# A change to a kernel

A Trainium2 kernel in raw Bass. Each change is traced through the code before it is run; then its result is given, and at the end why.

## The inputs

From the reference program:

~~~python
kernel_name = 'mk_gnn_resnorm_d2_gnn_r8_8beab9'
~~~

The reference program's inputs, by name, type and shape:

~~~text
x: float32 [6250, 128]
src: int32 [100000]
dst: int32 [100000]
edge_attr_16: float32 [100000, 16]
L0_gnn_W1: float32 [272, 128]
L0_gnn_b1: float32 [128]
L0_gnn_W2: float32 [128, 128]
L0_gnn_b2: float32 [128]
L0_gnn_W3: float32 [256, 128]
L0_gnn_b3: float32 [128]
L0_gnn_W4: float32 [128, 128]
L0_gnn_b4: float32 [128]
L1_gnn_eps: float32 []
L1_gnn_W1: float32 [128, 128]
L1_gnn_b1: float32 [128]
L1_gnn_W2: float32 [128, 128]
L1_gnn_b2: float32 [128]
L1_gnn_gamma: float32 [128]
L1_gnn_beta: float32 [128]
~~~

## The kernel

This version passes the check below. Parts that the changes do not touch are left out, as marked.

~~~python
from contextlib import ExitStack
import concourse.bass as bass
from concourse import mybir
ACT = mybir.ActivationFunctionType
ALU = mybir.AluOpType
AX_X = mybir.AxisListType.X
AX_XY = mybir.AxisListType.XY
F32 = mybir.dt.float32
I32 = mybir.dt.int32
ds = bass.ds
P = 128
D = 128
FE = 16
CH = 4
GE = CH * P
W = 64
PW = 2 * W
# ... lines 18 to 20 left out
RING = 8
# ... lines 22 to 25 left out
DW = 288
XW = 256
REL = 512
OCT = 8
EARLY_PART = 2
# ... lines 31 to 37 stand in the diff
LN_EPS = 1e-5
def done(n):
    return n + 1 + START
def landed(n):
    return 16 * (n + 1) + START
def build(nc, x, src, dst, ef, W1, b1, W2, b2, W3, b3, W4, b4, eps, V1, c1, V2, c2, gamma, beta, out):
    N, E = x.shape[0], src.shape[0]
    NG = -(-E // GE)
    NPAIR = NG // 2
    assert NG % 4 == 0 and N % P and NG > P
# ... lines 48 to 54 left out
    LAST_E = E - (NG - 1) * GE
# ... lines 56 to 77 left out
    with ExitStack() as ctx:
        def sb(name, shape, dt=F32):
            return ctx.enter_context(nc.sbuf_tensor(name, shape, dt))
        def sem(name):
            return ctx.enter_context(nc.semaphore(name))
        counters = {}
        def counter(name, engine):
            counters.setdefault(engine, []).append(sem(name))
            return counters[engine][-1]
        ident = sb("ident", [P, P])
# ... lines 88 to 94 left out
        wab = sb("wab", [P, 2 * D])
        wef = sb("wef", [P, D])
        own_rows = sb("own_rows", [P, P // FE])
# ... lines 98 to 101 left out
        cdeg = sb("cdeg", [P, D])
# ... lines 103 to 118 left out
        src_col = sb("src_col", [P, NG * CH], I32)
# ... lines 120 to 140 left out
        chunk_bases = sb("chunk_bases", [1, NCH], I32)
        dst_of = sb("dst_of", [P, NCH])
        even_odd = sb("even_odd", [P, 2])
        no_dst = sb("no_dst", [W, GE - LAST_E], I32)
        bases = sb("bases", [1, NPAIR, 4], I32)
        node_col = sb("node_col", [P, NPAIR])
        xT = sb("xT", [P, NPAD])
        S = sb("S", [P, NPAD])
        T = sb("T", [P, NPAD])
        x_rows = T[:, :].rearrange("p (t d) -> p t d", d=D)
# ... lines 151 to 156 stand in the diff
        dst_bc = sb("dst_bc", [P, 2, GE], I32)
        terms_l = sb("terms_l", [P, 2, 2, CH, P])
        terms_r = sb("terms_r", [P, 2, 2, CH, D])
# ... lines 160 to 163 left out
        msg = sb("msg", [P, 4, CH * D])
# ... lines 165 to 176 left out
        bank = [ctx.enter_context(nc.psum_tensor(f"bank{i}", [P, 512], F32)) for i in range(8)]
# ... lines 178 to 193 left out
        near_early = xs[:, :, :, :].rearrange("p u (c w) d -> p u c w d", w=2)
        hot_early = xTs[:, :, :].rearrange("p u (w e) -> p u w e", w=2)
        bc_early = As[:, 0, :, :].rearrange("p (u c) e -> p u (c e)", u=2)
        kept_early = As[:, 1, :, :].rearrange("p (u c) d -> p u c d", u=2)
        dst_early = [rows[:, :, :].rearrange("p a n -> p (a n)")[:, 0:EARLY_PART * DW]
# ... lines 199 to 205 stand in the diff
        x_near = [windows_of(terms_l[:, :, :, :, :].rearrange("p a b c d -> p (a b c d)"), OCT),
                  windows_of(terms_r[:, :, :, :, :].rearrange("p a b c d -> p (a b c d)"), OCT),
                  windows_of(msg[:, :, :].rearrange("p a n -> p (a n)"), OCT),
                  windows_of(xs[:, :, :, :].rearrange("p u t d -> p (u t d)"), OCT // 2) +
                  windows_of(xTs[:, :, :].rearrange("p u n -> p (u n)"), OCT // 2)]
# ... lines 211 to 213 left out
        wef_in = sem("wef_in")
# ... lines 215 to 225 left out
        gathered = [sem(f"gathered_{s}") for s in range(RING)]
# ... lines 227 to 229 left out
        consts = sem("consts")
        iota_kept = sem("iota_kept")
# ... lines 232 to 237 stand in the diff
        OF_SRC, OF_DST = 1, 2
        lo_made = sem("lo_made")
# ... lines 240 to 263 left out
        from_x_turned = sem("from_x_turned")
        from_x_kept = sem("from_x_kept")
# ... lines 266 to 278 left out
        ef_turned = counter("ef_turned", "pe")
        efT_made = counter("efT_made", "act")
# ... lines 281 to 287 stand in the diff
        agg_ps = counter("agg_ps", "pe")
        agg_added = counter("agg_added", "dve")
# ... lines 290 to 358 left out
        def of_pair(lag, body):
            return lag, NPAIR, body
        def of_unit(lag, body):
            def at_even(i, m, q):
                if m % 2 == 0:
                    body(i // 2 if isinstance(i, int) else q * 2 + m // 2)
            return lag, 2 * UNITS, at_even
# ... lines 366 to 399 left out
        def steps(eng, limit, special, *stages):
            total = max(lag + count for lag, count, _ in stages)
            def plain(s):
                for lag, count, body in stages:
                    if 0 <= s - lag < count:
                        body(s - lag, (s - lag) % STEPS, (s - lag) // STEPS)
            def active(t):
                first, last = t * STEPS, t * STEPS + STEPS - 1
                inside = [lag <= first and last - lag < count for lag, count, _ in stages]
                partly = [lag <= last and first - lag < count for lag, count, _ in stages]
                whole = last < limit and inside == partly and not any(first <= s <= last for s in special)
                return inside if whole else None
            t = 0
            while t * STEPS < total:
                end, inside = t, active(t)
                while inside and active(end) == inside:
                    end += 1
                if end - t > 1:
                    with eng.Fori(t, end) as q:
                        for p in range(STEPS):
                            for run, (lag, count, body) in zip(inside, stages):
                                if run:
                                    m = (p - lag) % STEPS
                                    body(q * STEPS + (p - lag), m, q + (p - lag - m) // STEPS)
                    t = end
                else:
                    for s in range(t * STEPS, min(t * STEPS + STEPS, total)):
                        plain(s)
                    t += 1
        def blocks(*stages):
            def sized(body):
                return lambda b, u, t: body(b, u, t, TAIL if b == NB else BT)
            skewed(NB + 1, [(lag, sized(body)) for lag, body in stages])
        def only_at(parts):
            return lambda i, *_: parts[i]() if isinstance(i, int) and i in parts else None
        def at_steps(parts):
            return 0, NPAIR, only_at(parts)
# ... lines 437 to 501 left out
        def in_banks(lag, body):
            return [of_unit_in(0, FIRST_BEFORE, lag, lambda j: body(j, bank[6])),
                    of_unit_in(FIRST_BEFORE, UNITS - 1, lag, lambda j: body(j, bank[2])),
                    of_unit_in(UNITS - 1, UNITS, lag, lambda j: body(j, bank[0]))]
# ... lines 506 to 509 left out
        SORTED = 43
        FIRST_EARLY = SORTED + 2
        FIRST_BEFORE = (FIRST_EARLY + 3 - 8) // 2
        TURNS = (21, 22, 24, 25, 28, 29, 31, 32, 35, 36, 40, 41)
# ... lines 514 to 519 left out
        def load_rows(eng, rows, of, s):
            eng.dma_start(rows[:, 0, :], of[0:P * GE].rearrange("(g e) -> g e", e=GE)).then_inc(s, 16)
            eng.dma_start(rows[0:GT - 1, 1, :],
                          of[P * GE:(NG - 1) * GE].rearrange("(g e) -> g e", e=GE)).then_inc(s, 16)
            eng.dma_start(rows[GT - 1:GT, 1, 0:LAST_E], row(of[(NG - 1) * GE:E])).then_inc(s, 16)
            eng.dma_start(rows[GT - 1:GT, 1, LAST_E:GE], row(of[E - (GE - LAST_E):E])).then_inc(s, 16)
# ... lines 526 to 531 left out
        def _(sp):
            start_counters(sp, "sp")
            def load_block(b, to_in):
# ... lines 535 to 537 left out
                else:
                    sp.wait_ge(consts, 1)
                    sp.dma_start(x_rows[0:LAST_ROWS, NB * BT, :], x[NB * BN:N, :]).then_inc(to_in, 16)
            def store_A(b):
                sp.wait_ge(A_made, done(b))
                rows = x_rows[:, b * BT:min((b + 1) * BT, NT), :]
                if b < NB:
                    sp.dma_start(A_d[b * BN:(b + 1) * BN, :].rearrange("(p t) d -> p t d", t=BT), rows) \
# ... lines 546 to 551 stand in the diff
                    if b == 5:
                        load_rows(sp, src_rows, src, src_in)
# ... lines 554 to 557 left out
            def load_pair(k, m, q):
# ... lines 559 to 561 left out
                for h in range(2):
                    to = dst_bc[(1 - h) * W:(2 - h) * W, u, :]
                    if last and h:
                        sp.dma_start(to[:, 0:LAST_E], row(dst[(NG - 1) * GE:E]).to_broadcast([W, LAST_E])) \
                            .then_inc(dst_bc_in[u], 16)
                        sp.dma_start(to[:, LAST_E:GE], no_dst[:, :]).then_inc(dst_bc_in[u], 16)
# ... lines 568 to 571 left out
                to = ef_s[:, u, :].rearrange("p (h f) -> p h f", h=2)
                if last:
# ... lines 574 to 576 left out
                    sp.dma_start(to[0:LAST_P, 1, :],
                                 ef[e0 + GE:E, :].rearrange("(p j) f -> p (j f)", j=CH)).then_inc(ef_in[u], 16)
# ... lines 579 to 584 left out
            def load_weights():
                for to, of in ((w2[:, :], W2), (w3[:, :, :], W3.rearrange("(h k) n -> k h n", h=2)),
# ... lines 587 to 593 left out
                    sp.dma_start(to, of).then_inc(w_in, 16)
# ... lines 595 to 598 left out
            def load_unit1(n, first, count, slot):
                sp.wait_ge(y_made, done(reused(n, slot)))
                sp.dma_start(x1_rows[:, slot or 0, 0:count, :],
                             x1_d[rows_of(first, count), :].rearrange("(t p) d -> p t d", t=count)) \
                    .then_inc(x1_in[slot or 0], 16)
# ... lines 604 to 625 left out
            def load_early(e, m, q):
# ... lines 627 to 629 left out
                sp.dma_start(bc_early[:, u, :], rel_d[ds(first, EARLY_PART), :].rearrange("c e -> (c e)").unsqueeze(0)
                             .to_broadcast([P, EARLY_PART * P])).then_inc(src_bc_in[u], 16)
                sp.wait_ge(rows_ps, done(e - 2))
                load_windows(first, EARLY_PART, [near_early[:, u, c, :, :] for c in range(EARLY_PART)], x_near_in[u])
            def load_octet(o, m, q):
# ... lines 635 to 637 left out
                sp.dma_start(src_bc[:, u, :], rel_d[first:first + OCT, :].rearrange("c e -> (c e)").unsqueeze(0)
                             .to_broadcast([P, OCT * P])).then_inc(src_bc_in[u], 16)
# ... lines 640 to 666 left out
        def _(pool):
            start_counters(pool, "pool")
            g = nc.gpsimd
            g.memset(ident[:, :], 0.0).then_inc(id_zero, 1)
# ... lines 671 to 682 left out
                   allow_small_or_imprecise_dtypes=True)
            g.memset(x_rows[:, NT - 1, :], 0.0)
            g.memset(misfits[:, :], 0.0)
            g.memset(lo[:, :], 0.0)
            g.memset(dst_col[:, (NG - 1) * CH:], PAD_DST)
            pool.wait_ge(id_zero, 1)
            g.affine_select(out=ident[:, :], in_=ident[:, :], compare_op=ALU.not_equal, fill=1.0, base=0,
# ... lines 690 to 703 stand in the diff
                    g.indirect_dma_start(
                        out=to[:, j * D:(j + 1) * D], out_offset=None, in_=table[0:rows, :],
                        in_offset=bass.IndirectOffsetOnAxis(ap=indices[:, j:j + 1], axis=0)).then_inc(gathered, 16)
            def gather_sources(k, u, t):
# ... lines 708 to 721 stand in the diff
                    pool.wait_ge(cols_sorted, 3)
# ... lines 723 to 729 stand in the diff
                k = FIRST + i
                for h in range(2):
                    g = 2 * i + h
                    if i >= RING // 2:
                        pool.wait_ge(agg_ps, done(i - RING // 2))
                    elif i >= RING // 2 - BRIDGED:
                        pool.wait_ge(octet_ps, done(EARLY + i - RING // 2 + BRIDGED))
                    gather_rows(x1_d, N, g % RING, src_col[:, (2 * k + h) * CH:(2 * k + h + 1) * CH],
                                gathered[g % RING])
# ... lines 739 to 750 left out
            def source_table_stored():
                for u in range(4):
                    pool.wait_ge(A_out[u], 16 * A_BLOCKS[u])
                pool.wait_ge(xT_made, done(RING - 1))
# ... lines 755 to 762 left out
            def any_rows(i):
                pool.wait_ge(any1_staged, done(i))
                pool.nop(nofuse=True)
                gather_rows(x1_d, N, 0, idx[:, 0, 0:CH], any1_x1_in)
            def any_order():
# ... lines 768 to 770 left out
                g.memset(T[:, :], 0.0).then_inc(any_zeroed, 1)
                pool.wait_ge(any_b_out, landed(NT - 1))
# ... lines 773 to 779 stand in the diff
        def _(act):
            start_counters(act, "act")
            a = nc.scalar
            act.dma_start(wab[:, :].rearrange("k (h n) -> k h n", h=2),
                          W1[0:2 * D, :].rearrange("(h k) n -> k h n", h=2)).then_inc(wab_in, 16)
            act.dma_start(b1_bc[:, :], row(b1).to_broadcast([P, D])).then_inc(w_in, 16)
            act.dma_start(wef[:, :], W1[2 * D:2 * D + FE, :].unsqueeze(0)
                          .to_broadcast([P // FE, FE, D])).then_inc(wef_in, 16)
# ... lines 788 to 794 stand in the diff
                a.copy(xT[:, cols(b, BT)].rearrange("d (p t) -> d p t", t=BT),
                       x_kept[b].rearrange("d (t p) -> d p t", t=BT)).then_inc(last_xT_made, 1)
            act.wait_ge(xT_made, done(RING - 1))
            act.wait_ge(last_xT_made, NB - RING)
            act.wait_ge(base_ready, 1)
            def zero_part(s):
                quarter = slice(s * NPAD // STEPS, (s + 1) * NPAD // STEPS)
                n = NPAD // STEPS // 2
                zeros = xt[:, 1, 0:1].unsqueeze(2)
# ... lines 804 to 807 left out
                a.copy(T[0:1, quarter].rearrange("p (h n) -> p h n", h=2),
                       zeros[0:1].to_broadcast([1, 2, n])).then_inc(zeroed, 1)
# ... lines 810 to 816 left out
            def edge_features(k, m, q):
                u = m % 2
                act.wait_ge(ef_turned, done(k))
                act.wait_ge(pre_ps, done(2 * k - 3))
                for h in range(2):
                    r = slice(h * W, (h + 1) * W)
                    a.copy(terms_l[r, u, h, :, :], bank[4][r, 0:P].unsqueeze(1).to_broadcast([W, CH, P]))
                    last = a.copy(terms_r[r, u, 1 - h, :, :], bank[4][r, P:2 * P].unsqueeze(1).to_broadcast([W, CH, P]))
# ... lines 825 to 833 stand in the diff
                act.wait_ge(upd_ps, done(of_run(j, run)))
                act.wait_ge(hnew_ps, done(of_run(j, run) - 1))
                n = tiles(j) * P
                a.activation(hid[:, 0:n], bank[5][:, 0:n], ACT.Silu, bias=b3_col[:, :]).then_inc(hid_made, 1)
# ... lines 838 to 857 left out
            def start_T(j, run=0):
                act.wait_ge(one_eps_made, 1)
                act.wait_ge(x1_turned, done(of_run(j, run)))
                a.activation(T[:, unit_cols(j)], turned_ps[:, 0:tiles(j) * P], ACT.Copy,
                             scale=one_eps[:, :]).then_inc(T_init, 1)
# ... lines 863 to 872 left out
            def hidden1(n, first, count, slot):
                act.wait_ge(z_ps, done(n))
                act.wait_ge(r_ps, done(reused(n, slot)))
                a.activation(hid1[:, slot or 0, 0:count * P], bank[5][:, 0:count * P], ACT.Relu,
                             bias=c1_col[:, :]).then_inc(z_made, 1)
            def store1(n, first, count, slot):
                act.wait_ge(o_made, done(n))
                if ends(first, count):
                    for t, rows in ((0, P), (1, LAST_ROWS)):
                        act.dma_start(out[ds((first + t) * P, rows), :], out_rows[0:rows, slot or 0, t, :]) \
                            .then_inc(o_out[slot or 0], 16)
                else:
                    act.dma_start(out[rows_of(first, count), :].rearrange("(t p) d -> p t d", t=count),
                                  out_rows[:, slot or 0, 0:count, :]).then_inc(o_out[slot or 0], 16)
# ... lines 887 to 897 left out
            def any_messages(i):
                act.wait_ge(any_ef_turned, done(i))
                act.wait_ge(any_pre_ps, done(i - 1))
                a.copy(terms_l[0:W, 0, 0, 0, :], bank[4][0:W, 0:P]).then_inc(any_efT_made, 1)
                act.wait_ge(any_pre_made, done(i))
                act.wait_ge(any_ps, done(i * NT - 1))
                a.activation(msg[:, 0, :], pre[:, :], ACT.Silu).then_inc(any_msg_made, 1)
# ... lines 905 to 909 left out
            steps(act, NPAIR - 2, range(STEPS), at_steps({s: lambda s=s: zero_part(s) for s in range(STEPS)}),
                  of_unit(8, hidden0), of_unit(10, store0), of_unit(11, start_T),
                  of_pair(1, edge_features), of_pair(0, window_x),
                  of_unit(9, lambda j: None if rsqrt_on_pool(j) else std0(j)), of_pair(2, messages(0)),
                  of_early(2, keep_early), of_pair(2, messages(1)))
            either_order(act, ordered1, any_order)
        @block.tensor
        def _(pe):
            start_counters(pe, "pe")
# ... lines 919 to 925 stand in the diff
                        last = nc.tensor.transpose(
                            bank[6 + q][:, j * P:j * P + n],
                            rows_f[0:n, q, :].rearrange("g (p j) -> g j p", j=CH)[:, j, :], ident[0:n, 0:n])
                last.then_inc(rows_turned, 1)
            pe.wait_ge(consts, 1)
            def turn_x(b, u, t, nt):
                x_block_in(pe, b)
                pe.wait_ge(x_kept_made, done(b - 2))
                for j in range(nt):
                    last = nc.tensor.transpose(bank[u][:, j * P:(j + 1) * P], x_rows[:, b * BT + j, :], ident[:, :])
# ... lines 936 to 944 left out
            def spread_bases():
                pe.wait_ge(diag_made, 1)
                mm(bank[5][:, 0:2 * P], ones[:, :], base_diag[:, :, :].rearrange("p q g -> p (q g)"),
                   start=True, stop=True).then_inc(base_turned, 1)
            def sum_misfits():
                pe.wait_ge(misfits_made, 6)
                pe.wait_ge(sums_added, done(SORTED - 4))
                mm(bank[2 + SORTED % 2][0:1, XW:XW + 6], ones[:, 0:1], misfits[:, :],
                   start=True, stop=True).then_inc(misfits_summed, 1)
            blocks((0, turn_x), (1, terms), (0, only_at({
# ... lines 955 to 961 stand in the diff
            pe.wait_ge(last_xT_made, NB - RING)
            def weight_products():
                pe.wait_ge(w_in, 16 * 14)
                nc.tensor.transpose(bank[6][:, 0:D], w2[:, :], ident[:, :]).then_inc(w2_turned, 1)
                pe.wait_ge(w2_ready, 1)
                mm(bank[6][:, D:2 * D], w2t[:, :], w3[:, 1, :], start=True, stop=True)
                mm(bank[6][0:1, 2 * D:3 * D], b2_col[:, :], w3[:, 1, :], start=True, stop=True).then_inc(w23_ps, 1)
                pe.wait_ge(w23_ready, 1)
            def turn_ef(k, m, q):
# ... lines 971 to 976 left out
                mm(bank[4][:, P:2 * P], xw[:, :], wab[:, D:2 * D], start=True, stop=True).then_inc(ef_turned, 1)
            def turn_from_x(k):
                for h in range(2):
                    g = 2 * k + h
                    pe.wait_ge(gathered[g], 16 * CH)
                    for j in range(CH):
                        last = nc.tensor.transpose(bank[5 + h][:, j * P:(j + 1) * P],
                                                   from_x[g][:, j * D:(j + 1) * D], ident[:, :])
                    last.then_inc(from_x_turned, 1)
# ... lines 986 to 992 stand in the diff
            def pre_sums(k, m, q):
                u = m % 2
                pe.wait_ge(efT_made, done(k))
# ... lines 996 to 1010 stand in the diff
                pe.wait_ge(sums_added, done(k - 2))
                for c in range(2 * CH):
                    if c % CH == 0:
                        pe.wait_ge(msg_made, done(2 * k + c // CH))
                    mm(bank[2 + u][:, 0:PW], msg[:, 2 * u + c // CH, c % CH * D:(c % CH + 1) * D], oh[:, u, c, :],
                       start=c == 0, stop=c == 2 * CH - 1)
                mm(bank[2 + u][0:1, PW:2 * PW], deg_col[:, m:m + 1], ident[:, :],
                   start=True, stop=True).then_inc(sums_ps, 1)
            def hidden0(j, turned, run=0):
# ... lines 1020 to 1024 left out
                mm(bank[5][:, 0:n], cdeg[0:1, :], T[0:1, at], start=False, stop=True).then_inc(upd_ps, 1)
# ... lines 1026 to 1035 left out
            def ordered_out0(j, ps):
                pe.wait_ge(sums_added, done(min(2 * j + 4, NPAIR - 1) if isinstance(j, int) else 2 * j + 4))
# ... lines 1038 to 1050 left out
            def keys_to_columns(s, h, run):
                ps = sort_bank(s)
# ... lines 1053 to 1058 left out
            def keys_to_rows(s, h, run):
                ps = sort_bank(s)
# ... lines 1061 to 1066 left out
            def sources_to_chunks(s, h):
                ps = sort_bank(s)
# ... lines 1069 to 1091 left out
            def keys_taken(s, *_):
                if not isinstance(s, int):
                    return
                if s - 1 in TURNS:
                    pe.wait_ge(keys_read, TURNS.index(s - 1) + 1)
                elif s == SORTED + 1:
                    pe.wait_ge(misfits_added, 1)
            def neighbour_sums(k, m, q):
# ... lines 1100 to 1102 left out
                for c in range(2 * CH):
                    s = 2 * m + c // CH
                    if c % CH == 0:
                        pe.wait_ge(gathered[s], 16 * CH * (-(-(NPAIR + BRIDGED - m) // STEPS) + q + 1))
# ... lines 1107 to 1113 left out
            def early_rows(e, m, q):
# ... lines 1115 to 1118 left out
                pe.wait_ge(efT_made, done(min(k, NPAIR - 1) if isinstance(k, int) else k))
# ... lines 1120 to 1147 left out
            def bridge_sums(x):
                pe.wait_ge(dst_hot_made, done(EARLY + x))
                for c in range(OCT):
                    slot = (2 * (NPAIR + x) + c // CH) % RING
                    if c % CH == 0:
                        pe.wait_ge(gathered[slot], 16 * CH * ((NPAIR + x) // STEPS + 1))
# ... lines 1154 to 1192 left out
            def any_dst_term(j):
                pe.wait_ge(any_xw_made, done(j))
                pe.wait_ge(any_b_made, done(j - 1))
                mm(bank[4][:, P:2 * P], xw[:, :], wab[:, D:2 * D], start=True, stop=True).then_inc(any_b_ps, 1)
            def any_pre(i):
                pe.wait_ge(any_ef_in, landed(i))
                pe.wait_ge(any_efT_made, done(i - 1))
                nc.tensor.transpose(bank[4][:, 0:P], ef_s[:, 0, :], ident[:, :]).then_inc(any_ef_turned, 1)
# ... lines 1201 to 1218 left out
            def any_order():
                for x in range(BRIDGED):
                    for h in range(2):
                        pe.wait_ge(gathered[(2 * (NPAIR + x) + h) % RING], 16 * CH * ((NPAIR + x) // STEPS + 1))
                each_tile(pe, any_dst_term)
                pe.wait_ge(any_b_made, done(NT - 1))
                pe.wait_ge(ef_in[0], 16 * (NPAIR // 2 + 1))
                all_groups(pe, any_pre, lambda w, n: any_sums(msg, any_oh_made, any_added, any_ps, n))
                pe.wait_ge(any_added, done(NG * NT - 1))
                all_units0(pe, lambda j, run: hidden0(j, j - 1, run), lambda j, run: out0(j, bank[6], run), lambda j, run: turn_x1(j, j, run))
# ... lines 1229 to 1239 stand in the diff
        @block.vector
        def _(dve):
            start_counters(dve, "dve")
            ve_ = nc.vector
            def cols_of(of, column, last_p):
                dve.wait_ge(rows_turned, of)
                for q, g0, n in ((0, 0, P), (1, P, GT - 1)):
                    ps = bank[6 + q][:, :].rearrange("p (j g) -> p g j", j=CH)
# ... lines 1248 to 1254 left out
            def keep_A(b, u, t, nt):
                dve.wait_ge(ab_ps, done(b))
                ve_.tensor_tensor(x_rows[:, b * BT:b * BT + nt, :],
                                  bank[2 + u][:, 0:nt * D].rearrange("p (t d) -> p t d", d=D),
                                  b1_bc[:, :].unsqueeze(1).to_broadcast([P, nt, D]), ALU.add).then_inc(A_made, 1)
# ... lines 1260 to 1265 left out
            def least_dst():
                dve.wait_ge(rows_prep, OF_DST)
# ... lines 1268 to 1292 left out
            def find_misfits():
                dve.wait_ge(cols_ready, OF_DST)
# ... lines 1295 to 1305 left out
            def relative_dst():
                dve.wait_ge(cols_ready, OF_DST)
# ... lines 1308 to 1316 left out
            ve_.tensor_reduce(own_rows[:, :], ident[:, :].rearrange("p (q f) -> p q f", f=FE), AX_X,
                              ALU.add).then_inc(own_rows_made, 1)
            dve.wait_ge(w_in, 16)
            blocks((1, keep_A), (1, order_xT), (0, only_at({
                4: lambda: to_float(src_rows, src_rows_f, src_in),
                6: lambda: cols_of(OF_SRC, src_col, P).then_inc(cols_ready, 1),
                7: lambda: to_float(dst_rows, dst_rows_f, dst_in), 8: least_dst, 9: diagonals,
# ... lines 1324 to 1330 stand in the diff
                dve.wait_ge(w_in, 16 * 14)
                ve_.tensor_scalar_add(one_eps[:, :], one_eps[:, :], 1.0).then_inc(one_eps_made, 1)
# ... lines 1333 to 1336 left out
                ve_.tensor_copy(cdeg[0:1, :], bank[6][0:1, 2 * D:3 * D]).then_inc(w23_ready, 1)
            dve.wait_ge(iota_kept, 1)
            def one_hots(first, read, made):
                def body(k, m, q):
                    u = m % 2
                    dve.wait_ge(read, done(k - 2))
                    shape = [P, 2 * CH, PW]
                    ve_.tensor_tensor(oh[:, u, :, :], iota_ps.unsqueeze(1).to_broadcast(shape),
                                      dst_rel[:, ds((k + first) * (2 * CH), 2 * CH)].unsqueeze(2).to_broadcast(shape),
                                      ALU.is_equal).then_inc(made, 1)
                return body
            sort_count = [0]
            def keep_from_x(k):
# ... lines 1350 to 1356 stand in the diff
            def sort_wait():
                dve.wait_ge(sort_steps, sort_count[0])
            def find_blocks():
                ve_.tensor_reduce(block_min[:, :], pair_bc[:, 0:FIRST].rearrange("p (b k) -> p b k", b=NBLK), AX_X, ALU.min)
                ve_.tensor_reduce(block_of_row[:, :], ident[0:ROWS, 0:ROWS].rearrange("p (b r) -> p b r", b=NBLK), AX_X,
                                  ALU.add)
                for b in range(3):
                    last = ve_.tensor_reduce(sign[:, b:b + 1], ident[0:ROWS, 0:ROWS]
                                             .rearrange("p (a t c) -> p t a c", t=2, c=1 << b)[:, 0, :, :], AX_XY, ALU.add)
# ... lines 1366 to 1445 left out
            def take_rows(s, h, n, b):
                sort_wait()
                dve.wait_ge(keys_turned, n)
                ve_.tensor_scalar(key_rows[:, h * XW:(h + 1) * XW], bank[2 + s % 2][0:ROWS, XW:2 * XW],
                                  sign[:, b:b + 1], None, ALU.mult).then_inc(keys_read, 1)
# ... lines 1451 to 1495 left out
            def sort_edges(s, *_):
# ... lines 1497 to 1567 left out
            def windows(k, m, q):
# ... lines 1569 to 1571 left out
                dve.wait_ge(pre_ps, done(2 * k - 3))
                dve.wait_ge(sums_ps, done(k - DEEP))
                for h in range(2):
                    r = slice((1 - h) * W, (2 - h) * W)
# ... lines 1576 to 1593 stand in the diff
                                for i in range(3)]
                dve.wait_ge(zeroed, STEPS)
                dve.wait_ge(sums_ps, done(k))
                dve.wait_ge(sums_added, done(k - 1))
                ve_.tensor_tensor(S[:, ds(at, PW)], S[:, ds(at, PW)], bank[2 + u][:, 0:PW], ALU.add)
                ve_.tensor_tensor(T[0:1, ds(at0, W)], T[0:1, ds(at0, W)],
                                  bank[2 + u][0:1, PW + W:2 * PW], ALU.add).then_inc(deg_added, 1)
                dve.wait_ge(deg_added, done(k))
                ve_.tensor_tensor(T[0:1, ds(at1, W)], T[0:1, ds(at1, W)],
                                  bank[2 + u][0:1, PW:PW + W], ALU.add).then_inc(sums_added, 1)
            def add_neighbours(k, m, q):
# ... lines 1605 to 1609 left out
                ve_.tensor_tensor(T[:, ds(at, PW)], T[:, ds(at, PW)], bank[2 + u][:, 0:PW],
                                  ALU.add).then_inc(agg_added, 1)
# ... lines 1612 to 1619 left out
            def add_bridge(x):
# ... lines 1621 to 1624 left out
                ve_.tensor_tensor(T[:, ds(at, DW)], T[:, ds(at, DW)], bank[4 + 2 * x][:, 0:DW],
                                  ALU.add).then_inc(block_added, 1)
            def bridge_hots(x):
                target_hots(dst_hot[:, x, :, :], (EARLY_BLOCKS + x) * BLOCK_OCTETS * OCT, OCT)
            def add_block(o, m, q):
                if o % LATE == LATE - 1:
# ... lines 1631 to 1635 left out
                    ve_.tensor_tensor(T[:, ds(at, DW)], T[:, ds(at, DW)], bank[4][:, 0:DW],
                                      ALU.add).then_inc(block_added, 1)
# ... lines 1638 to 1641 left out
            def target_hots(hot, first, count):
                shape = [P, count, DW]
# ... lines 1644 to 1685 left out
            def rows0(j, ps, run=0):
# ... lines 1687 to 1690 left out
                ve_.scalar_tensor_tensor(out=v[:, t, :], in0=xt[:, t, :], scalar=2.0, in1=every_row(tiles(j), b4_bc),
                                         op0=ALU.mult, op1=ALU.add).then_inc(xb_made, 1)
                dve.wait_ge(xb_made, done(n))
                dve.wait_ge(hnew_ps, done(n))
                ve_.tensor_tensor(v[:, t, :], of_bank(ps, tiles(j)), v[:, t, :], ALU.add).then_inc(v_made, 1)
                stats(n, tiles(j), 0, v, v_made, st_made, mv_made)
            def ordered_norm0(j):
# ... lines 1698 to 1710 left out
            def rows1(n, first, count, slot):
                dve.wait_ge(x1_in[slot or 0], x1_before[slot or 0] + 16 * (turn_of(n, slot) + 1))
                ve_.tensor_tensor(v[:, 0:count, :], x1_rows[:, slot or 0, 0:count, :], every_row(count, c2_bc),
                                  ALU.add).then_inc(rb_made, 1)
                dve.wait_ge(rb_made, done(n))
                dve.wait_ge(r_ps, done(n))
                ve_.tensor_tensor(v[:, 0:count, :], of_bank(bank[6], count), v[:, 0:count, :],
                                  ALU.add).then_inc(r_made, 1)
                stats(n, count, 0, v, r_made, rst_made, rmv_made)
            def norm1(n, first, count, slot):
# ... lines 1721 to 1734 left out
                ve_.scalar_tensor_tensor(out=y[:, 0:count, :], in0=nrm[:, 1, 0:count, :], scalar=0.0,
                                         in1=x1_rows[:, slot or 0, 0:count, :],
                                         op0=ALU.max, op1=ALU.add).then_inc(y_made, 1)
                stats(n, count, 1, y, y_made, yst_made, ymv_made)
            def norm2(n, first, count, slot):
                invert(count, 1, ystd_made, done(n), yinv_made, done(n))
                dve.wait_ge(o_out[slot or 0], stored(reused(n, slot), slot))
# ... lines 1742 to 1756 left out
            def add_tile(w, n, moved, oh_ready, summed, added, layer):
                dve.wait_ge(moved, done(n - 1))
                dve.wait_ge(summed, done(n - 1))
                shape = [P, CH, P]
# ... lines 1761 to 1769 left out
                to = T if layer else S
                ve_.tensor_tensor(to[:, at], to[:, at], bank[2][:, 0:P], ALU.add).then_inc(added, 1)
            def any_terms(i):
# ... lines 1773 to 1776 left out
                ve_.tensor_tensor(pre[:, :], gath[:, 0, :], gath[:, 1, :], ALU.add).then_inc(any_ab_made, 1)
                dve.wait_ge(any_ab_made, done(i))
                dve.wait_ge(any_pre_ps, done(i))
                ve_.tensor_tensor(pre[:, :], bank[0][:, :], pre[:, :], ALU.add).then_inc(any_pre_made, 1)
            def any_order():
# ... lines 1782 to 1784 left out
                all_units0(dve, lambda j, run: rows0(j, bank[6], run), norm0)
                dve.wait_ge(T_init, done(2 * UNITS - 1))
                dve.wait_ge(x1_out, landed(2 * NT - 1))
                all_groups(dve, lambda i: pick(i, any1_moved, any1_copied, any1_staged), lambda w, n: add_tile(
# ... lines 1789 to 1797 stand in the diff
        'L0_gnn_b3', 'L0_gnn_W4', 'L0_gnn_b4', 'L1_gnn_eps', 'L1_gnn_W1', 'L1_gnn_b1', 'L1_gnn_W2', 'L1_gnn_b2',
        'L1_gnn_gamma', 'L1_gnn_beta']
# ... lines 1800 to 1815 left out
~~~

## The check

Each version is built for the chip and then run in the instruction-level simulator with its race detector on. The run must end, and the outputs must be finite and agree with the reference within bounds. A version can fail by a data race, a semaphore race, a deadlock, NaN or inf, wrong values, a read of memory that it has not written, or a refusal by the build. The simulator fills memory that was never written with NaN and refuses most reads of bytes that still belong to an earlier tile.

## Change 1, to the kernel above

~~~diff
--- before.py
+++ after.py
@@ -31,7 +31,7 @@
 EARLY_TILES = 16
 BEHIND = 3
 BRIDGED = 2
-FROM_X = 2
+FROM_X = 4
 LATEST = 5
 ROW_STAGES = [(turn, bit) for turn in range(1, 10) for bit in reversed(range(turn))]
 PAD_DST = -1000.0
@@ -151,6 +151,8 @@
         xs = sb("xs", [P, 2, BT, D])
         xTs = sb("xTs", [P, 2, BN])
         As = sb("As", [P, 2, BT, D])
+        first_src = sb("first_src", [P, 2 * FROM_X, CH], I32)
+        from_x_more = sb("from_x_more", [P, 2 * FROM_X - 4, CH * D])
         idx = sb("idx", [P, 2, CH], I32)
         xw = sb("xw", [P, 2 * W])
         gath = sb("gath", [P, RING, CH * D])
@@ -199,7 +201,8 @@
                      .rearrange("p (c n) -> p c n", c=EARLY_PART) for rows in (src_rows_f, dst_rows_f)]
         rows_early_ps = bank[4][:, 2 * P:4 * P]
         sums_early_ps = bank[6][:, P:P + DW]
-        from_x = [xs[:, h, :, :].rearrange("p t d -> p (t d)") for h in range(2)] + [xTs[:, h, :] for h in range(2)]
+        from_x = [xs[:, h, :, :].rearrange("p t d -> p (t d)") for h in range(2)] + [xTs[:, h, :] for h in range(2)] + \
+            [from_x_more[:, h, :] for h in range(2 * FROM_X - 4)]
         x1_rows = As[:, 0, :, :].rearrange("p (s t) d -> p s t d", s=2)
         hid1 = pre[:, :].rearrange("p (s n) -> p s n", s=2)
         out_rows = dst_rows_f[:, 0, :].rearrange("p (s t d) -> p s t d", s=2, t=2)
@@ -232,6 +235,7 @@
         zeroed = sem("zeroed")
         own_rows_made = sem("own_rows_made")
         wef_ready = sem("wef_ready")
+        first_src_in = sem("first_src_in")
         rows_prep = sem("rows_prep")
         rows_turned = sem("rows_turned")
         cols_ready = sem("cols_ready")
@@ -281,7 +285,6 @@
         pre_ps = counter("pre_ps", "pe")
         msg_made = counter("msg_made", "act")
         sums_ps = counter("sums_ps", "pe")
-        rows_added = counter("rows_added", "dve")
         deg_added = counter("deg_added", "dve")
         sums_added = counter("sums_added", "dve")
         oh1_made = counter("oh1_made", "dve")
@@ -546,6 +549,8 @@
                         .then_inc(A_out[b % 4], 16)
                 else:
                     sp.dma_start(A_d[NB * BN:NPAD, :], rows[:, 0, :]).then_inc(A_out[b % 4], 16)
+            sp.dma_start(first_src[:, :, :], src[0:2 * FROM_X * GE].rearrange("(g p j) -> p g j", p=P, j=CH)) \
+                .then_inc(first_src_in, 16)
             for blocks_of, to_in in zip(X_BLOCKS, x_in):
                 for b in blocks_of:
                     load_block(b, to_in)
@@ -690,14 +695,6 @@
                             pattern=[[-1, P]], channel_multiplier=1).then_inc(consts, 1)
             g.memset(cdeg[:, :], 0.0)
             g.memset(no_dst[:, :], int(PAD_DST))
-            pool.wait_ge(own_rows_made, 1)
-            pool.wait_ge(wef_in, 16)
-            for u in range(2):
-                for h in range(2):
-                    shape = [P, CH, D]
-                    g.tensor_tensor(terms_r[:, u, h, :, :], wef[:, :].unsqueeze(1).to_broadcast(shape),
-                                    own_rows[:, h * CH:(h + 1) * CH].unsqueeze(2).to_broadcast(shape),
-                                    ALU.mult).then_inc(wef_ready, 1)
             def gather_rows(table, rows, slot, indices, gathered, to=None):
                 to = gath[:, slot, :] if to is None else to
                 for j in range(CH):
@@ -708,14 +705,17 @@
                 if k >= NPAIR:
                     gather_bridge(k)
                     return
+                if k == 0:
+                    pool.wait_ge(first_src_in, 16)
                 if k == FROM_X:
+                    pool.wait_ge(cols_ready, OF_SRC)
                     source_table_stored()
                 for g in (2 * k, 2 * k + 1):
                     if k < FROM_X:
-                        gather_rows(x, N, g, src_col[:, g * CH:(g + 1) * CH], gathered[g], from_x[g])
+                        gather_rows(x, N, g, first_src[:, g, :], gathered[g], from_x[g])
                         continue
-                    if g >= RING:
-                        pool.wait_ge(rows_added, done(g - RING))
+                    if g >= 2 * FROM_X + RING:
+                        pool.wait_ge(pre_ps, done(g - RING))
                     gather_rows(A_d, N, g % RING, src_col[:, g * CH:(g + 1) * CH], gathered[g % RING])
             def gather_bridge(k):
                 if k == NPAIR:
@@ -723,7 +723,7 @@
                     pool.wait_ge(x1_made, done(EARLY_TILES))
                 for h in range(2):
                     g = 2 * k + h
-                    pool.wait_ge(rows_added, done(g - RING))
+                    pool.wait_ge(pre_ps, done(g - RING))
                     gather_rows(x1_d, EARLY_TILES * P, g % RING, bridge_rows[:, k - NPAIR, h * CH:(h + 1) * CH],
                                 gathered[g % RING])
             def gather_neighbours(i, u, t):
@@ -773,7 +773,6 @@
                 all_groups(pool, any_terms)
                 pool.wait_ge(x1_out, landed(2 * NT - 1))
                 all_groups(pool, any_rows)
-            pool.wait_ge(cols_ready, OF_SRC)
             skewed(NPAIR + BRIDGED, [(0, gather_sources), (9, rsqrt0_of)])
             either_order(pool, ordered1, any_order)
         @block.scalar
@@ -788,7 +787,16 @@
             def keep_x(b, u, t, nt):
                 act.wait_ge(x_turned, done(b))
                 a.copy(x_kept[b], bank[u][:, 0:nt * P]).then_inc(x_kept_made, 1)
-            blocks((0, keep_x))
+            def edge_weights(u, h):
+                if u == 0 and h == 0:
+                    act.wait_ge(own_rows_made, 1)
+                    act.wait_ge(wef_in, 16)
+                for j in range(CH):
+                    c = h * CH + j
+                    last = a.activation(terms_r[:, u, h, j, :], wef[:, :], ACT.Copy, scale=own_rows[:, c:c + 1])
+                last.then_inc(wef_ready, 1)
+            blocks((0, keep_x), (0, only_at({7 + 2 * u + h: lambda u=u, h=h: edge_weights(u, h)
+                                             for u in range(2) for h in range(2)})))
             act.wait_ge(wef_ready, 4)
             act.wait_ge(x_kept_made, done(NB))
             for b in range(RING, NB):
@@ -825,9 +833,11 @@
                 last.then_inc(efT_made, 1)
             def messages(h):
                 def body(k, m, q):
-                    act.wait_ge(rows_added, done(2 * k + h))
-                    of = msg[:, 2 * (m % 2) + h, :]
-                    a.activation(of, of, ACT.Silu).then_inc(msg_made, 1)
+                    g = 2 * k + h
+                    act.wait_ge(pre_ps, done(g))
+                    act.wait_ge(sums_ps, done(k - 2))
+                    a.activation(msg[:, 2 * (m % 2) + h, :], bank[h][:, :],
+                                 ACT.Silu).then_inc(msg_made, 1)
                 return body
             def hidden0(j, run=0):
                 act.wait_ge(w_in, 16 * 14)
@@ -919,7 +929,7 @@
             mm = nc.tensor.matmul
             def turn_rows(rows_f, of):
                 pe.wait_ge(rows_prep, of)
-                if of > OF_SRC:
+                if of > 1:
                     pe.wait_ge(cols_ready, of - 1)
                 for q, n in ((0, P), (1, GT)):
                     for j in range(CH):
@@ -955,7 +965,7 @@
                 6: lambda: turn_rows(src_rows_f, OF_SRC), 10: spread_bases})))
             turn_rows(dst_rows_f, OF_DST)
             pe.wait_ge(A_made, done(NB))
-            pe.wait_ge(cols_ready, OF_DST)
+            pe.wait_ge(cols_ready, 2)
             pe.wait_ge(base_ready, 1)
             pe.wait_ge(wef_ready, 4)
             pe.wait_ge(xT_made, done(RING - 1))
@@ -986,7 +996,7 @@
             def add_from_x(g, ps):
                 pe.wait_ge(from_x_kept, g + 1)
                 for j in range(CH):
-                    mm(ps[:, j * D:(j + 1) * D], gath[:, g, j * P:(j + 1) * P], wab[:, 0:D], start=False, stop=False)
+                    mm(ps[:, j * D:(j + 1) * D], from_x[g][:, j * P:(j + 1) * P], wab[:, 0:D], start=False, stop=False)
                 for j in range(CH):
                     last = mm(ps[:, j * D:(j + 1) * D], ident[:, :], b1_bc[:, :], start=False, stop=j == CH - 1)
                 last.then_inc(pre_ps, 1)
@@ -996,15 +1006,16 @@
                 pe.wait_ge(ohT_made, done(2 * k + 1))
                 for h in range(2):
                     g = 2 * k + h
-                    from_rows = isinstance(k, int) and k < FROM_X
-                    pe.wait_ge(rows_added, done(g - 2))
+                    pe.wait_ge(msg_made, done(g - 2))
                     for j in range(CH):
-                        last = mm(bank[h][:, j * D:(j + 1) * D], terms_l[:, u, h, j, :], terms_r[:, u, h, j, :],
-                                  start=j == 0, stop=j == CH - 1 and not from_rows)
-                    if from_rows:
+                        mm(bank[h][:, j * D:(j + 1) * D], terms_l[:, u, h, j, :], terms_r[:, u, h, j, :],
+                           start=j == 0, stop=False)
+                    if isinstance(k, int) and k < FROM_X:
                         add_from_x(g, bank[h])
-                    else:
-                        last.then_inc(pre_ps, 1)
+                        continue
+                    slot = 2 * m + h
+                    pe.wait_ge(gathered[slot], 16 * CH * (q + 1))
+                    mm(bank[h][:, :], ident[:, :], gath[:, slot, :], start=False, stop=True).then_inc(pre_ps, 1)
             def message_sums(k, m, q):
                 u = m % 2
                 pe.wait_ge(oh_made, done(k))
@@ -1229,11 +1240,11 @@
                 all_groups(pe, any_gathered, lambda w, n: any_sums(gath, any1_oh_made, any1_added, any1_ps, n))
                 pe.wait_ge(any1_added, done(NG * NT - 1))
                 all_units1(pe, hidden1, out1)
-            steps(pe, NPAIR - 2, (4,) + TURNS + tuple(s + 1 for s in TURNS) + (SORTED, SORTED + 1),
+            steps(pe, NPAIR - 2, (FROM_X + 1,) + TURNS + tuple(s + 1 for s in TURNS) + (SORTED, SORTED + 1),
                   of_early(3, early_kept), of_pair(1, turn_ef), of_pair(2, pre_sums), of_early(3, early_sums),
                   of_early(2, early_rows), (0, NPAIR, keys_taken),
                   of_unit_in(FIRST_BEFORE, UNITS - 1, 9, hnew_read), of_pair(3, message_sums),
-                  at_steps({4: weight_products, **{k + 1: lambda k=k: turn_from_x(k) for k in range(FROM_X)}}),
+                  at_steps({FROM_X + 1: weight_products, **{k + 1: lambda k=k: turn_from_x(k) for k in range(FROM_X)}}),
                   of_unit(10, ordered_turn_x1), *in_banks(8, ordered_out0), of_unit(7, ordered_hidden0),
                   (0, NPAIR, turn_keys))
             either_order(pe, ordered1, any_order)
@@ -1324,7 +1335,7 @@
                 11: window_bases})))
             cols_of(OF_DST, dst_col, LAST_P).then_inc(cols_ready, 1)
             relative_dst()
-            dve.wait_ge(cols_ready, OF_SRC)
+            dve.wait_ge(cols_ready, 2)
             ve_.tensor_copy(iota_ps, iota_w[:, 0:PW]).then_inc(iota_kept, 1)
             dve.wait_ge(rel_ready, 1)
             def weight_products():
@@ -1350,7 +1361,7 @@
                 for h in range(2):
                     g = 2 * k + h
                     dve.wait_ge(from_x_turned, g + 1)
-                    ve_.tensor_copy(gath[:, g, :], bank[5 + h][:, :]).then_inc(from_x_kept, 1)
+                    ve_.tensor_copy(from_x[g], bank[5 + h][:, :]).then_inc(from_x_kept, 1)
             def sort_step(instruction):
                 sort_count[0] += 1
                 return instruction.then_inc(sort_steps, 1)
@@ -1576,18 +1587,6 @@
                     ve_.tensor_scalar(terms_l[r, u, h, :, :],
                                       dst_bc[r, u, :].rearrange("n (p j) -> n j p", j=CH), node_col[r, ds(k, 1)],
                                       None, ALU.is_equal, ALU.add, accum_out=deg_col[r, m:m + 1]).then_inc(ohT_made, 1)
-            def add_rows(k, m, q):
-                u = m % 2
-                dve.wait_ge(sums_ps, done(k - 2))
-                for h in range(2):
-                    slot = 2 * m + h
-                    to = msg[:, 2 * u + h, :]
-                    dve.wait_ge(pre_ps, done(2 * k + h))
-                    if isinstance(k, int) and k < FROM_X:
-                        ve_.tensor_copy(to, bank[h][:, :]).then_inc(rows_added, 1)
-                        continue
-                    dve.wait_ge(gathered[slot], 16 * CH * (q + 1))
-                    ve_.tensor_tensor(to, bank[h][:, :], gath[:, slot, :], ALU.add).then_inc(rows_added, 1)
             def add_sums(k, m, q):
                 u = m % 2
                 at, at0, at1 = [dve.value_load(bases[0:1, ds(k, 1), i], min_val=0, max_val=NPAD - (W if i else PW))
@@ -1789,9 +1788,9 @@
                     w, n, any1_moved, any1_oh_made, any1_ps, any1_added, 1))
                 all_units1(dve, rows1, norm1, norm2)
             steps(dve, NPAIR - 2, range(1, SORTED + 2), at_steps({
-                5: weight_products, **{k + 2: lambda k=k: keep_from_x(k) for k in range(FROM_X)}}), *in_banks(9, rows0),
+                FROM_X + 2: weight_products, **{k + 2: lambda k=k: keep_from_x(k) for k in range(FROM_X)}}), *in_banks(9, rows0),
                   of_early(4, add_early), of_pair(1, windows), of_pair(2, one_hots(0, sums_ps, oh_made)),
-                  of_pair(2, add_rows), of_unit(9, ordered_norm0), of_pair(3, add_sums), (0, NPAIR, sort_edges),
+                  of_unit(9, ordered_norm0), of_pair(3, add_sums), (0, NPAIR, sort_edges),
                   of_early(1, early_hots))
             either_order(dve, ordered1, any_order)
 _INS = ['x', 'src', 'dst', 'edge_attr_16', 'L0_gnn_W1', 'L0_gnn_b1', 'L0_gnn_W2', 'L0_gnn_b2', 'L0_gnn_W3',
~~~

### Trace

1. Hunks in order.
- FROM_X goes from 2 to 4.
- New SBUF `first_src` [P,8,4] I32 and `from_x_more` [P,4,512], and `from_x` grows to eight entries.
- New semaphore `first_src_in`; counter `rows_added` is removed.
- SP loads `first_src` before the x blocks.
- Pool loses the `terms_r` products and the `cols_ready` wait before its loop. It gathers with `first_src`, and its ring guard becomes `g >= 2 * FROM_X + RING` on `pre_ps`. The bridge guard also uses `pre_ps`.
- ACT gains `edge_weights` at blocks 7 to 10, and `messages` reads `bank[h]`.
- PE: `add_from_x` reads `from_x[g]`, `pre_sums` adds the gathered rows through `ident`, and `weight_products` moves to step 5.
- DVE: `keep_from_x` writes in place, `add_rows` goes, and `weight_products` moves to step 6.

2. Are the `first_src` indices right? 2*4*512 = 4096 edges viewed "(g p j) -> p g j" give edge 512g+4p+j at [p,g,j]. The turned rows use "g (p j) -> g j p", the same map. Pool waits `first_src_in` 16 at k == 0, and one DMA feeds that semaphore. This is sound.

3. Do `terms_r` values survive the move to ACT? `own_rows` has P // FE = 8 columns and c = h*4+j covers 0..7. ACT waits `own_rows_made` 1 and `wef_in` 16 first. The four calls make `wef_ready` 4, which ACT and PE wait for. DVE uses block index 11 in the same `blocks` scheme, so indices 7..10 exist. A [P,1] scale in SBUF is a legal ACT operand.

4. In-place `from_x`: PE transposes `from_x[g]` into `bank[5 + h]` and increments `from_x_turned`; DVE waits g+1 and overwrites `from_x[g]`; PE waits `from_x_kept` g+1. Is bank 5/6 reused too soon by `turn_from_x(k)` at PE step k+1? In that step `pre_sums(k-1)` comes earlier in the stage list and has waited `from_x_kept` 2k, so both copies are out. At step 5 `pre_sums(3)` waits 8 before `weight_products` touches bank 6. Closed.

5. Can these steps deadlock? PE step 4 turns pair 3; DVE step 5 keeps it; PE step 5 consumes it and starts `weight_products`; DVE step 6 answers. DVE step 5 also needs `sums_ps` of pair 2, issued by PE step 5 before its `at_steps` stage, and `pre_ps` done(5) from PE step 4. No cycle appears. Special step 5 unrolls steps 4..7, so k = 3 is an int in `pre_sums`.

6. Waits lost with `add_rows`: `sums_ps` done(k-2) protected `msg`, and `messages` now has it. `pre_ps` done(g) is there too. Bank h is rewritten at g+2 after `msg_made` done(g), the ACT read. The gathered wait moved to PE: k = 4, m = 0, q = 1 needs 16*4*2 = 128 on `gathered[0]`. PSUM flags: only j == 0 has start, clearing the bank; later columns overwrite and the ident matmul accumulates. Correct.

7. Ring data. g = 8..15 now write `gath` slots 0..7 for the first time in the edge phase. `source_table_stored` waits `xT_made` done(RING - 1). g = 16 waits `pre_ps` done(8), the ident matmul that reads slot 0. Data in `gath` is protected from that side. The layout of `x_kept` is left out.

8. Ring semaphores: does skipping the guard for g = 8..15 also drop an order on `gathered`? Pool issues g = 0 as four DMAs, +16 each on `gathered[0]`, total 64. At k = 4, g = 8 issues four more on `gathered[8 % 8]`, the same semaphore, with `g >= 16` false and so no `pre_ps` wait. PE's `turn_from_x(0)` waits `gathered[0]` >= 64.

9. Is anything else between those issues? At k == FROM_X Pool waits `cols_ready` 1, `A_out` totals and `xT_made` done(RING - 1). These come from DVE and the SP stores of A; none follows from the landing of g = 0 or from PE passing its wait on it. Lines after 754 are left out, but the printed waits contain nothing on `gathered` or `from_x_turned`. PE reaches `turn_from_x(0)` only at step 1, after `A_made` done(NB) and `wef_ready`, so g = 8 can be issued around that time or before.

10. Could queue order close it? The Trainium skill's page "DMA: Bandwidth & Descriptors" says that two DMAs in flight sharing one semaphore can let a wait pass before the earlier has landed, since later engine completions fill the count, and that nothing orders DMAs across the 16 engines. So 64 can be reached by part of g = 0 plus part of g = 8. The same holds for `gathered[1]` to `gathered[7]`.

11. In the old code g >= 8 waited `rows_added` done(g - 8). For g-8 in 0..3 that followed `pre_ps`, after PE's `gathered` wait of 64; for 4..7 DVE itself had waited 64. The removed guard had carried both the data order and the semaphore order. The new `from_x` buffers replace only the data part.

12. Bridge and later ring trips: g >= 16 waits `pre_ps` done(g-8), issued after PE's wait for that slot's previous total. Those are ordered.

13. Space: the growth is 128 + 8192 bytes per partition; the total cannot be formed from the printed lines. Hidden uses of `rows_added` cannot be seen either.

14. Weighing: arithmetic, PSUM and step order hold. The open place is `gathered[0..7]`: the PE wait of 64 can be met by increments of either g or g+8, with no order between Pool's second issue and PE's wait. The forecast is a semaphore race. A stale read of `from_x` would be its consequence. The remaining chance of passing rests on whether these DMA increments are taken as ordered by their queue.

Verdict before the run: it fails with a semaphore race (chance of passing: 32 in 100).

### Result

The version failed with a semaphore race.

~~~text
SemaphoreRace: PE (I-12466) waits for semaphore $115 gathered_0 >= 64, which can be met by Pool (I-5933) (incremented it to 16), Pool (I-5936) (incremented it to 32), Pool (I-5939) (incremented it to 48), Pool (I-5942) (incremented it to 64) and also by Pool (I-6035) (incremented it to 80), Pool (I-6038) (incremented it to 96), Pool (I-6041) (incremented it to 112), Pool (I-6044) (incremented it to 128): on hardware the wait may pass after either.
~~~

## Trying a fix

Step 8 found this: PE's `gathered_0 >= 64` is met by increments 16 to 64 of g = 0 or 80 to 128 of g = 8. Pool must first see `from_x_turned` at `g - RING + 1`, which keeps the new buffers; g = 9 to 15 need it too.

~~~diff
--- before.py
+++ after.py
@@ -717,4 +717,6 @@
                     if g >= 2 * FROM_X + RING:
                         pool.wait_ge(pre_ps, done(g - RING))
+                    elif g >= RING:
+                        pool.wait_ge(from_x_turned, g - RING + 1)
                     gather_rows(A_d, N, g % RING, src_col[:, g * CH:(g + 1) * CH], gathered[g % RING])
             def gather_bridge(k):
~~~

PE increments `from_x_turned` for g only after its wait of 64 on `gathered[g]`, so every increment of g + 8 is now ordered after that wait. Pool needs counts 1 to 8, which PE reaches by step 4, while PE first needs g = 8 at step 6, so no cycle shows. The SBUF total and orders in left-out lines that `rows_added` carried remain the risk. Chance of passing: 82 in 100.

The patched version failed with a data race.

~~~text
RaceCondition: Single-core race (core 0)
WRITE(cdeg) without proper synchronization with prior op WRITE(cdeg) which is Pool instruction #22, but this WRITE is only synchronized with Pool instructions through #21.
Prior Instruction I-5928 :  PL Memset out=[dt.float32@cdeg_set:[[128, 128], [1, 128]]] mode=Const constant=0 
Current Instruction I-18138 : DVE TensorCopy out=[dt.float32@cdeg_set:[[128, 1], [1, 128]]] in=[dt.float32@bank6_set+256:[[512, 1], [1, 128]]]  update:S[w23_ready]++1
~~~

### A second try, on top of the first

The message no longer names `gathered_0`; it shows another fault, which the first one hid. DVE's `tensor_copy` into `cdeg[0:1, :]` in `weight_products` follows Pool's `g.memset(cdeg[:, :], 0.0)`, Pool instruction #22, but is synchronized only through #21, likely the `affine_select` that increments `consts`. Before the change, Pool's products incremented `wef_ready` after both memsets, and PE's wait of 4 passed that order to DVE through `w23_ps`. Change 1 moved these increments to ACT, so nothing publishes #22. The memset of `no_dst`, read by SP's DMA in `load_pair`, lost its increment too. Both must come before an increment that their users wait for. Placing them before `affine_select` serves both: SP and PE wait for `consts`, and no new semaphore is needed.

~~~diff
--- before.py
+++ after.py
@@ -691,9 +691,9 @@
             g.memset(lo[:, :], 0.0)
             g.memset(dst_col[:, (NG - 1) * CH:], PAD_DST)
+            g.memset(cdeg[:, :], 0.0)
+            g.memset(no_dst[:, :], int(PAD_DST))
             pool.wait_ge(id_zero, 1)
             g.affine_select(out=ident[:, :], in_=ident[:, :], compare_op=ALU.not_equal, fill=1.0, base=0,
                             pattern=[[-1, P]], channel_multiplier=1).then_inc(consts, 1)
-            g.memset(cdeg[:, :], 0.0)
-            g.memset(no_dst[:, :], int(PAD_DST))
             def gather_rows(table, rows, slot, indices, gathered, to=None):
                 to = gath[:, slot, :] if to is None else to
~~~

The increment of `consts` now follows both memsets. DVE's copy is already ordered after the `consts` increment if #21 is that instruction, and SP waits for `consts` before it loads the tail of x, ahead of the pairs. Values and counts stay the same, and the memsets need no earlier result. The risk left is a further order that `rows_added` or Pool's `wef_ready` carried to a left-out line. Chance of passing: 80 in 100.

The patched version passed the check.

The run confirms that the order on `gathered` and the memset move suffice together for the check; the patched version was not run on a chip. It cures both faults and keeps `FROM_X = 4`. It gives up issuing g = 8 to 15 before PE has turned g - 8, and `consts` now comes after two more memsets. No run tested the `no_dst` move alone. Change 1's diff prints `affine_select` directly before the memset of `cdeg` (#22), so #21 is `affine_select`, as the try took as likely. That DVE waits for `w23_ps` before its copy rests on left-out lines.

## Why change 1 failed

Two rules decide the case. By the check's rule for counting waits, where the increments come from DMAs as here, an increment that the wait did not count must be ordered after the wait, or after the increments that it counted. Before the change `rows_added, done(g - RING)` supplied that order.

The Trainium skill's page "DMA: Bandwidth & Descriptors" gives the chip side: two DMAs in flight on one semaphore can let a wait pass before the first has landed. A chip could therefore transpose stale `from_x[0]`.

The second rule concerns two engines that touch the same bytes, at least one of them writing; here both write. The later access must be ordered after the earlier one, for instance by a wait for an increment made by the earlier instruction or by a later compute instruction of its engine. `consts` was incremented before the memset of `cdeg`, so waiting for it said nothing about that memset. The order had come only as a side effect of the products behind it in Pool's program. Without it the check cannot rule out that a late memset puts zeros over the row that DVE copies from `bank[6]`, so that PE's `cdeg[0:1, :]` term in `hidden0` would be lost.

The trace in hindsight. Step 8 decided the first fault, with step 9 on Pool's printed waits and step 11 on what the removed wait had carried; these findings hold.

The trace missed the second fault. Step 1 lists the products that Pool loses, and step 3 checks their values and the count of 4 on ACT, but no step asks what else Pool's increments of `wef_ready` had ordered. Step 14 is therefore too narrow in naming `gathered[0..7]` as the open place: the first try's run showed the lost order on `cdeg`.

The recounted numbers hold: 64 per slot, 128 for k = 4, `from_x_kept` 2k, and growth of 128 + 8192 bytes. The total that step 13 could not form fits, since the patched version passed. The first result settles the doubt left in step 14: Pool's queue order does not make these increments ordered for the check.

To carry over. When a buffer guard on a ring is dropped because the data moved elsewhere, check that the semaphores reused by ring slot still have their next increments ordered after the consumer's earlier wait, or after the increments which that wait counts. When work moves to another engine, check which earlier reads and writes its old increments had also ordered for other engines.
